# A change to a kernel

A Trainium2 kernel in Tile. Each change is traced through the code before it is run; then its result is given, and at the end why.

## The inputs

From the reference program:

~~~python
kernel_name = 'mk_adj_preln_d2_adj_64_8a1050'
~~~

The reference program's inputs, by name, type and shape:

~~~text
x: float32 [4096, 64]
adj: float32 [4096, 4096]
L0_gnn_weight: float32 [64, 64]
L0_gnn_bias: float32 [64]
L1_gnn_weight: float32 [64, 64]
L1_gnn_bias: float32 [64]
~~~

## The kernel

This version passes the check below. Parts that the changes do not touch are left out, as marked.

~~~python
import math
from contextlib import ExitStack
import numpy as np
import concourse.bass as bass
import concourse.tile as tile
from concourse import mybir
from concourse.masks import make_identity, make_lower_triangular
from concourse._compat import with_exitstack
F32 = mybir.dt.float32
BF16 = mybir.dt.bfloat16
F8 = mybir.dt.float8e4
AF = mybir.ActivationFunctionType
ALU = mybir.AluOpType
AX = mybir.AxisListType
PSUM = bass.MemoryType.PSUM
P = 128
LN_EPS = 1e-5
MIN_NORM = 1e-15
DEG_MIN = 1e-8
MAX_NEIGH = 100.0
CLIP2 = 2.0 * math.atanh(float(np.float32(1.0 - 1e-5)))
HALF_CLIP2 = float(np.float32(CLIP2 / 2.0))
CLIP2 = 2.0 * HALF_CLIP2
U_MIN = 2e-4
U_SLOPE = 2.0 * (2.0 / 3.0 - 8.0 / 15.0 * U_MIN)
Y_MIN = 2.0 ** -24
B_MIN = 1e-7
LN_SHIFT = 34
LN2 = math.log(2.0)
BIG = 128.0
W_SHIFT = 26
I32 = mybir.dt.int32
I16 = mybir.dt.int16
F8W = mybir.dt.float8e5
QB = 8
GRP = 16
CAND = 24
ELL = 8
EXTRA = 8
TAILW = CAND - ELL + EXTRA
SUB = 40
REST = 64
TB = 2
MAXT = 3
ROW1 = 4096.0
NH = 2
W8_SHIFT = 14
ONE = 14
LD = 3
DIG = 5
CNT0 = 288
MAX_DEG = 30
TANH_LOW = 0.09
TANH_C = [-1 / 3, 2 / 15, -17 / 315, 62 / 2835, -1382 / 155925, 21844 / 6081075]
TANH_TOP = 20.0
@with_exitstack
def dense_path(
    ctx: ExitStack,
    tc: tile.TileContext,
    x: bass.AP,
    adj: bass.AP,
    w0: bass.AP,
    b0: bass.AP,
    w1: bass.AP,
    b1: bass.AP,
    out: bass.AP,
):
    nc = tc.nc
    N, D = x.shape
    NB = N // P
    SB = 4
    SW = SB * P
    NS = NB // SB
    DA = D + 2
    x_v = x.rearrange("(b p) c -> p b c", p=P)
    out_v = out.rearrange("(b p) c -> p b c", p=P)
    const = ctx.enter_context(tc.tile_pool(name="const", bufs=1))
    maskp = ctx.enter_context(tc.tile_pool(name="mask", bufs=1))
    vp = ctx.enter_context(tc.tile_pool(name="vp", bufs=1, space=bass.MemoryType.DRAM))
    nc.scalar.preload_act_table_set("natural_log_exp_and_others")
    ident = const.tile([P, P], F32, name="ident")
    make_identity(nc, ident)
    ones = const.tile([P, P], F32, name="ones")
    nc.vector.memset(ones, 1.0)
    shp_c = const.tile([P, 1], F32, name="shp_c")
    nc.vector.memset(shp_c, 0.5 * LN_SHIFT * LN2)
    shm_c = const.tile([P, 1], F32, name="shm_c")
    nc.vector.memset(shm_c, -0.5 * LN_SHIFT * LN2)
    low_c = const.tile([P, 1], F32, name="low_c")
    nc.vector.memset(low_c, U_SLOPE * U_MIN)
    one_deg = const.tile([P, D + 3], BF16, name="one_deg")
    nc.vector.memset(one_deg, 0.0)
    nc.vector.memset(one_deg[:, D + 2 : D + 3], 1.0)
    ident_b = const.tile([P, P], BF16, name="ident_b")
    nc.vector.tensor_copy(ident_b, ident)
    w0_sb = const.tile([D, D], F32, name="w0_sb")
    nc.scalar.dma_start(out=w0_sb, in_=w0)
    w1_sb = const.tile([D, D], F32, name="w1_sb")
    nc.scalar.dma_start(out=w1_sb, in_=w1)
    b0_sb = const.tile([P, D], F32, name="b0_sb")
    nc.scalar.dma_start(out=b0_sb, in_=b0.partition_broadcast(P))
    b1_sb = const.tile([P, D], F32, name="b1_sb")
    nc.scalar.dma_start(out=b1_sb, in_=b1.partition_broadcast(P))
    def cols(t, n=D):
        return t.unsqueeze(2).to_broadcast([t.shape[0], t.shape[1], n])
    def layernorm_relu(pool, xin, h, sq):
        mean = pool.tile([P, NB], F32, name="ln_mean")
        ve = pool.tile([P, NB], F32, name="ln_ve")
        r = pool.tile([P, NB], F32, name="ln_r")
        t = pool.tile([P, NB], F32, name="ln_t")
        nc.vector.tensor_reduce(mean, xin, AX.X, ALU.add)
        nc.vector.tensor_scalar(mean, mean, 1.0 / D, None, ALU.mult)
        nc.vector.tensor_tensor(h, xin, cols(mean), ALU.subtract)
        nc.scalar.activation(sq, h, AF.Square)
        nc.vector.tensor_reduce(ve, sq, AX.X, ALU.add)
        nc.vector.tensor_scalar(ve, ve, 1.0 / D, LN_EPS, ALU.mult, ALU.add)
        nc.scalar.activation(r, ve, AF.Ln)
        nc.scalar.activation(r, r, AF.Exp, scale=-0.5)
        nc.vector.tensor_tensor(t, r, r, ALU.mult)
        nc.vector.tensor_tensor(t, t, ve, ALU.mult)
        nc.vector.tensor_scalar(t, t, -0.5, 1.5, ALU.mult, ALU.add)
        nc.vector.tensor_tensor(r, r, t, ALU.mult)
        nc.vector.scalar_tensor_tensor(h, h, 0.0, cols(r), ALU.max, ALU.mult)
    masks = [maskp.tile([P, NB, SW], F8, name=f"mask{s}") for s in range(NS)]
    v_dram = vp.tile([N, D], F32, name="v_dram")
    with ExitStack() as l0:
        keep = l0.enter_context(tc.tile_pool(name="keep", bufs=1))
        hb = keep.tile([P, NB, DA + 1], F32, name="hb")
        lhs = keep.tile([DA, N], F32, name="lhs")
        bv = keep.tile([P, NB], F32, name="bv")
        ab = keep.tile([P, NB], F32, name="ab")
        rb = keep.tile([P, NB], F32, name="rb")
        sg = keep.tile([P, NB], F32, name="sg")
        nsg = keep.tile([P, NB], F32, name="nsg")
        kap = keep.tile([P, NB], F32, name="kap")
        with tc.tile_pool(name="prep", bufs=1) as prep, tc.tile_pool(
            name="prep_ps", bufs=2, space=PSUM
        ) as pps:
            xin = prep.tile([P, NB, D], F32, name="xin")
            nc.sync.dma_start(out=xin, in_=x_v)
            h = prep.tile([P, NB, D], F32, name="h")
            sq = prep.tile([P, NB, D], F32, name="sq")
            x2 = prep.tile([P, NB], F32, name="x2")
            layernorm_relu(prep, xin, h, sq)
            nc.scalar.activation(sq, h, AF.Square)
            nc.vector.tensor_reduce(x2, sq, AX.X, ALU.add)
            nc.vector.tensor_scalar(bv, x2, -1.0, 1.0, ALU.mult, ALU.add)
            nc.vector.tensor_scalar(ab, bv, -1.0, None, ALU.mult)
            nc.vector.scalar_tensor_tensor(ab, bv, B_MIN, ab, ALU.max, ALU.max)
            nc.vector.reciprocal(rb, ab)
            nc.vector.tensor_scalar(sg, bv, 0.0, 2.0, ALU.is_ge, ALU.mult)
            nc.vector.tensor_scalar(sg, sg, -1.0, None, ALU.add)
            nc.vector.tensor_scalar(nsg, sg, -HALF_CLIP2, None, ALU.mult)
            nc.vector.tensor_scalar(kap, bv, MIN_NORM, 0.5, ALU.max, ALU.mult)
            nc.vector.tensor_tensor(kap, kap, rb, ALU.mult)
            nc.vector.tensor_tensor(hb[:, :, 0:D], h, cols(rb), ALU.mult)
            nc.vector.tensor_tensor(hb[:, :, D : D + 1], x2.unsqueeze(2), rb.unsqueeze(2), ALU.mult)
            nc.vector.tensor_copy(hb[:, :, D + 1 : D + 2], rb.unsqueeze(2))
            nc.vector.memset(hb[:, :, DA : DA + 1], 0.0)
            for g in range(NS):
                tp = pps.tile([P, SW], F32, name="tp")
                for k in range(SB):
                    nc.tensor.transpose(tp[0:DA, bass.ts(k, P)], hb[:, g * SB + k, 0:DA], ident)
                nc.scalar.copy(lhs[:, bass.ts(g, SW)], tp[0:DA, :])
        adjp = l0.enter_context(tc.tile_pool(name="adjp", bufs=4))
        work = l0.enter_context(tc.tile_pool(name="work", bufs=4))
        work3 = l0.enter_context(tc.tile_pool(name="work3", bufs=3))
        work2 = l0.enter_context(tc.tile_pool(name="work2", bufs=2))
        side = l0.enter_context(tc.tile_pool(name="side", bufs=2))
        fin = l0.enter_context(tc.tile_pool(name="fin", bufs=1))
        ps_u = l0.enter_context(tc.tile_pool(name="ps_u", bufs=2, space=PSUM))
        ps_a = l0.enter_context(tc.tile_pool(name="ps_a", bufs=2, space=PSUM))
        ps_g = l0.enter_context(tc.tile_pool(name="ps_g", bufs=2, space=PSUM))
        ps_m = l0.enter_context(tc.tile_pool(name="ps_m", bufs=2, space=PSUM))
        def group(s):
            hb2 = fin.tile([P, SB, DA], F32, name="hb2")
            blk = hb[:, bass.ts(s, SB), :]
            nc.vector.tensor_scalar(hb2[:, :, 0:D], blk[:, :, 0:D], -2.0, None, ALU.mult)
            nc.vector.tensor_copy(hb2[:, :, D : D + 1], blk[:, :, D + 1 : D + 2])
            nc.vector.tensor_copy(hb2[:, :, D + 1 : D + 2], blk[:, :, D : D + 1])
            tp = ps_m.tile([P, SW], F32, name="mi")
            for k in range(SB):
                nc.tensor.transpose(tp[0:DA, bass.ts(k, P)], hb2[:, k, :], ident)
            rhs = side.tile([DA, SW], F32, name="rhs")
            nc.scalar.copy(rhs, tp[0:DA, :])
            sp = ps_m.tile([P, SW], F32, name="mi")
            for k in range(SB):
                dg = fin.tile([P, P], F32, name="dg")
                b = s * SB + k
                nc.vector.tensor_scalar(dg, ident, sg[:, b : b + 1], None, ALU.mult)
                nc.tensor.matmul(sp[:, bass.ts(k, P)], lhsT=ones, rhs=dg, start=True, stop=True)
            sgb = side.tile([P, SW], BF16, name="sgb")
            nc.scalar.copy(sgb, sp)
            return {
                "rhs": rhs,
                "sgb": sgb,
                "g": ps_g.tile([P, SW], F32, name="g"),
            }
        def load(s, j):
            a_sb = adjp.tile([P, SB, P], F32, name="a_sb")
            nc.sync.dma_start(
                out=a_sb,
                in_=adj[bass.ts(s, SW), bass.ts(j, P)].rearrange("(b p) f -> p b f", p=P),
            )
            return a_sb
        def distance(t):
            j, gr = t["j"], t["gr"]
            u_ps = ps_u.tile([P, SW], F32, name="u_ps")
            nc.tensor.matmul(
                u_ps, lhsT=lhs[:, bass.ts(j, P)], rhs=gr["rhs"], start=True, stop=True
            )
            t["u"] = u = work.tile([P, SW], F32, name="u")
            t["q"] = q = work3.tile([P, SW], F32, name="q")
            t["d"] = d = work3.tile([P, SW], F32, name="d")
            t["r"] = r = work.tile([P, SW], F32, name="r")
            nc.vector.tensor_scalar(u, u_ps, U_MIN, None, ALU.max)
            nc.scalar.activation(d, u_ps, AF.Relu, bias=low_c, scale=-U_SLOPE)
            nc.vector.scalar_tensor_tensor(q, gr["sgb"], sg[:, j : j + 1], u, ALU.mult, ALU.add)
            nc.vector.scalar_tensor_tensor(q, q, Y_MIN, u, ALU.max, ALU.mult)
            nc.scalar.activation(q, q, AF.Ln, scale=2.0 ** -LN_SHIFT)
            nc.scalar.activation(r, q, AF.Exp, bias=shm_c, scale=-0.5)
            nc.scalar.activation(q, q, AF.Exp, bias=shp_c, scale=0.5)
        def sum_roots(t):
            nc.gpsimd.tensor_tensor(t["u"], t["u"], t["q"], ALU.add)
        def arcsinh(t):
            nc.scalar.activation(t["u"], t["u"], AF.Ln, bias=1.0, scale=2.0)
        def clip(t):
            j, u, q = t["j"], t["u"], t["q"]
            nc.vector.tensor_scalar(
                q, t["gr"]["sgb"], nsg[:, j : j + 1], HALF_CLIP2, ALU.mult, ALU.add
            )
            nc.vector.scalar_tensor_tensor(u, u, CLIP2, q, ALU.min, ALU.max)
        def weigh_edges(t):
            nc.gpsimd.tensor_tensor(t["r"], t["u"], t["r"], ALU.mult)
            nc.gpsimd.tensor_tensor(t["r"], t["r"], t["d"], ALU.add)
        def transpose(t):
            a_ps = ps_a.tile([P, SW], BF16, name="a_ps")
            upper = t["a"].bitcast(BF16)
            for k in range(SB):
                nc.tensor.transpose(a_ps[:, bass.ts(k, P)], upper[:, k, 1 : 2 * P : 2], ident_b)
            nc.scalar.activation(masks[t["s"]][:, t["j"], :], a_ps, AF.Copy, saturate=False)
        def aggregate(t):
            s, j, r = t["s"], t["j"], t["r"]
            at = masks[s][:, j, :]
            g = t["gr"]["g"][0 : DA + 1, :]
            nc.tensor.matmul(g, lhsT=one_deg, rhs=at, start=(j == 0), stop=False)
            nc.vector.tensor_tensor(r, at, r, ALU.mult)
            nc.tensor.matmul(g, lhsT=hb[:, j, :], rhs=r, start=False, stop=(j == NB - 1))
        def finish(s, gr):
            bs = bass.ts(s, SB)
            gs = fin.tile([DA + 1, SW], F32, name="gs")
            nc.scalar.copy(gs, gr["g"][0 : DA + 1, :])
            gp = ps_m.tile([P, SW], F32, name="mi")
# ... lines 254 to 256 left out
            gc = fin.tile([P, SB, DA + 1], F32, name="gc")
            nc.vector.tensor_copy(gc, gpv)
            kd = fin.tile([P, SB], F32, name="kd")
            av = fin.tile([P, SB], F32, name="av")
            dt = fin.tile([P, SB], F32, name="dt")
            tmp = fin.tile([P, SB, D], F32, name="tmp")
# ... lines 263 to 280 left out
            tp = ps_m.tile([P, SW], F32, name="mi")
            for k in range(SB):
                nc.tensor.transpose(tp[0:D, bass.ts(k, P)], tmp[:, k, :], ident)
            at = fin.tile([DA + 1, SW], F32, name="gs")
            nc.scalar.copy(at[0:D, :], tp[0:D, :])
            tr = ps_m.tile([P, SW], F32, name="mi")
# ... lines 287 to 326 left out
    l1 = ctx.enter_context(tc.tile_pool(name="l1", bufs=1))
    x1 = l1.tile([P, NB, D], F32, name="x1")
    sup = l1.tile([P, NB, 2 * D], BF16, name="sup")
    sup3 = l1.tile([P, NB, D], BF16, name="sup3")
    tri_f = l1.tile([P, P], F32, name="tri_f")
    make_lower_triangular(nc, tri_f, val=1.0, diag=False)
    nc.vector.scalar_tensor_tensor(tri_f, ident, -BIG, tri_f, ALU.mult, ALU.add)
    before = l1.tile([P, P], BF16, name="before")
    nc.vector.tensor_copy(before, tri_f)
    rest = l1.tile([P, P], BF16, name="rest")
    nc.vector.tensor_scalar(rest, tri_f, -1.0, 1.0, ALU.mult, ALU.add)
    w_c = l1.tile([P, 1], F32, name="w_c")
    nc.vector.memset(w_c, -(BIG + W_SHIFT) * LN2)
    pair = l1.tile([P, D], F32, name="pair")
    nc.vector.tensor_tensor(pair, ident[:, 0:D], ident[:, D : 2 * D], ALU.add)
    rows = l1.tile([P, NB], mybir.dt.int32, name="rows")
    nc.gpsimd.iota(rows, pattern=[[P, NB]], base=0, channel_multiplier=1)
    with tc.tile_pool(name="mid", bufs=1) as mid, tc.tile_pool(name="mid2", bufs=2) as mid2, tc.tile_pool(
        name="mid_ps", bufs=2, space=PSUM
    ) as mps:
        nc.sync.dma_start(out=x1, in_=x_v)
        h = mid.tile([P, NB, D], F32, name="h1")
        sq = mid.tile([P, NB, D], F32, name="sq1")
        vn = mid.tile([P, NB], F32, name="vn")
        th = mid.tile([P, NB], F32, name="th")
        v_all = mid.tile([P, NB, D], F32, name="v_all")
# ... lines 353 to 369 left out
        for g in range(NS):
            bs = bass.ts(g, SB)
            tp = mps.tile([P, SW], F32, name="tp1")
            for k in range(SB):
                nc.tensor.transpose(tp[0:D, bass.ts(k, P)], h[:, g * SB + k, :], ident)
            ht = mid2.tile([D, SW], F32, name="ht")
            nc.scalar.copy(ht, tp[0:D, :])
            sp = mps.tile([P, SB, D], F32, name="sp1")
# ... lines 378 to 381 left out
            res = mid2.tile([P, SB, D], F32, name="res")
# ... lines 383 to 389 left out
    wk = ctx.enter_context(tc.tile_pool(name="wk", bufs=8))
    fk = ctx.enter_context(tc.tile_pool(name="fk", bufs=2))
    def write(s, o_ps, pool):
        bs = bass.ts(s, SB)
        ot = fk.tile([P, SW], F32, name="ot")
        nc.scalar.mul(ot, o_ps, 2.0**W_SHIFT)
        rp = pool.tile([P, SW], F32, name=f"t{s % 4}")
# ... lines 397 to 401 left out
        o_sb = fk.tile([P, SB, D], F32, name="o_sb")
        nc.vector.tensor_tensor(o_sb, rpv, x1[:, bs, :], ALU.add)
        nc.sync.dma_start(out=out_v[:, bs, :], in_=o_sb)
    for half in range(2):
        with tc.tile_pool(name=f"ps_t{half}", bufs=1, space=PSUM) as ps_t, tc.tile_pool(
            name=f"ps_o{half}", bufs=1, space=PSUM
        ) as ps_o:
            groups = range(half * 4, half * 4 + 4)
            t_ps = {s: ps_t.tile([P, SW], F32, name=f"t{s % 4}") for s in groups}
            o_ps = {s: ps_o.tile([P, SW], F32, name=f"o{s % 4}") for s in groups}
# ... lines 412 to 425 left out
            with tc.manual_schedule():
                prev = None
                for j in reversed(range(NB)):
                    for s in groups:
# ... lines 430 to 436 left out
                        )
                    if prev is not None:
                        gather(*prev)
                    ws = {}
                    for s in groups:
                        ws[s] = wk.tile([P, SW], BF16, name="w")
# ... lines 443 to 468 left out
):
    nc = tc.nc
    N, D = x.shape
    NB = N // P
    NQ = NB // QB
    QR = QB * P
    DT = D + 1
    JH = NB // NH
    HC = N // NH
    NG = N // GRP
    GB = P // GRP
    NSL = 2 * ELL + MAXT * TB
    SB = 4
    SW = SB * P
# ... lines 483 to 485 left out
    def nodes(v, b, n):
        h, j = divmod(b, JH)
        return v[:, h, j : j + n, :]
    dram = ctx.enter_context(tc.tile_pool(name="dram", bufs=1, space=bass.MemoryType.DRAM))
    tab_d = dram.tile([N, DT], F32, name="tab_d")
    hp_d = dram.tile([P, NB, 3 * DT], BF16, name="hp_d")
    tl_d = [dram.tile([QB, P, TAILW], F32, name=f"tl_d{q}") for q in range(NQ)]
    ta_d = [dram.tile([P, SUB], F32, name=f"ta_d{q}") for q in range(NQ)]
    flag_d = dram.tile([1, 1], I32, name="flag_d")
    tab_v = tab_d.rearrange("(p b) c -> p b c", b=NB)
    with ExitStack() as fast:
        fast.enter_context(tc.block(name="lists", schedule_with_timeline_sim=True))
        const = fast.enter_context(tc.tile_pool(name="const", bufs=1))
        maskp = fast.enter_context(tc.tile_pool(name="mask", bufs=1))
        nc.scalar.preload_act_table_set("natural_log_exp_and_others")
        ident = const.tile([P, P], F32, name="ident")
        make_identity(nc, ident)
        ident_b = const.tile([P, P], BF16, name="ident_b")
        nc.vector.tensor_copy(ident_b, ident)
        shp_c = const.tile([P, 1], F32, name="shp_c")
        nc.vector.memset(shp_c, 0.5 * LN_SHIFT * LN2)
        shm_c = const.tile([P, 1], F32, name="shm_c")
        nc.vector.memset(shm_c, -0.5 * LN_SHIFT * LN2)
        w_c = const.tile([P, 1], F32, name="w_c")
        nc.vector.memset(w_c, (W8_SHIFT + 1) * LN2)
        b0_sb = const.tile([P, D], F32, name="b0_sb")
        nc.scalar.dma_start(out=b0_sb, in_=b0.partition_broadcast(P))
        b1_sb = const.tile([P, D], F32, name="b1_sb")
        nc.scalar.dma_start(out=b1_sb, in_=b1.partition_broadcast(P))
        w0_sb = const.tile([D, D], F32, name="w0_sb")
        nc.scalar.dma_start(out=w0_sb, in_=w0)
        w1_sb = const.tile([D, D], F32, name="w1_sb")
        nc.scalar.dma_start(out=w1_sb, in_=w1)
        w1n_sb = const.tile([D, D], F32, name="w1n_sb")
        nc.vector.tensor_scalar(w1n_sb, w1_sb, -1.0, None, ALU.mult)
        tri = const.tile([P, P], BF16, name="tri")
        ones_b = const.tile([P, P], BF16, name="ones_b")
        nc.vector.memset(ones_b, 1.0)
        last = const.tile([P, P], F8W, name="last")
        part_i = const.tile([P, 1], I32, name="part_i")
        nc.gpsimd.iota(part_i, pattern=[[0, 1]], base=0, channel_multiplier=1)
        grp_i = const.tile([P, 1], I32, name="grp_i")
        nc.vector.tensor_scalar(grp_i, part_i, GB - 1, None, ALU.bitwise_and)
        grp = const.tile([P, 1], F32, name="grp")
        nc.vector.tensor_copy(grp, grp_i)
        col8_i = const.tile([P, GB], I32, name="col8_i")
        nc.gpsimd.iota(col8_i, pattern=[[1, GB]], base=0, channel_multiplier=0)
        gm = const.tile([P, GB], F32, name="gm")
        nc.vector.tensor_scalar(gm, col8_i, grp, None, ALU.is_equal)
        pw_i = const.tile([P, 1], I32, name="pw_i")
# ... lines 536 to 538 left out
        pk = const.tile([P, 2, 32], BF16, name="pk")
        nc.vector.memset(pk, 0.0)
        nc.vector.tensor_scalar(pk[:, 0, 0:GB], gm, pw_i.bitcast(F32), None, ALU.mult)
        gn = const.tile([1, CNT0 + NH * 32], BF16, name="gn")
        ones_r = const.tile([1, P], BF16, name="ones_r")
        nc.vector.memset(ones_r, 1.0)
        ones_c = const.tile([P, 1], F32, name="ones_c")
        nc.vector.memset(ones_c, 1.0)
        row_b = const.tile([P, 1], F32, name="row_b")
        nc.vector.tensor_copy(row_b, part_i)
        nc.vector.tensor_scalar(row_b, row_b, ROW1, ROW1 - NG, ALU.mult, ALU.add)
        row128 = const.tile([P, P], BF16, name="row128")
        full = const.tile([P, NQ, 6], F32, name="full")
        nc.vector.memset(full, 0.0)
        bv = const.tile([P, NB], F32, name="bv")
        kap = const.tile([P, NB], F32, name="kap")
        srb = const.tile([P, NB], F32, name="srb")
        deg = const.tile([P, NB], F32, name="deg")
        ell_v = const.tile([P, NB, ELL], F32, name="ell_v")
        ell_i = const.tile([P, NB, ELL], I32, name="ell_i")
        tail_i = const.tile([P, NB, TB], I32, name="tail_i")
        tail_r = const.tile([P, NB, TB], F32, name="tail_r")
        acc = const.tile([P, NB, D], F32, name="acc")
        nc.scalar.copy(acc, b1_sb.unsqueeze(1).to_broadcast([P, NB, D]))
        def cols(t, n=D):
            return t.unsqueeze(2).to_broadcast([t.shape[0], t.shape[1], n])
        def layernorm_relu(pool, xin, h, sq):
            nb = xin.shape[1]
            mean = pool.tile([P, nb], F32, name="ln_mean")
            ve = pool.tile([P, nb], F32, name="ln_ve")
            r = pool.tile([P, nb], F32, name="ln_r")
            t = pool.tile([P, nb], F32, name="ln_t")
# ... lines 571 to 583 left out
        def tanh_over(pool, s):
            rn, n, th, p = (pool.tile(list(s.shape), F32, name=f"th_{k}") for k in "rntp")
# ... lines 586 to 592 left out
            nc.vector.tensor_tensor(n, s, rn, ALU.mult)
            nc.vector.tensor_scalar(n, n, TANH_TOP, None, ALU.min)
            nc.scalar.activation(n, n, AF.Exp, scale=2.0)
            nc.vector.tensor_scalar(th, s, TANH_LOW, None, ALU.min)
            nc.vector.tensor_scalar(p, th, TANH_C[-1], None, ALU.mult)
            for c in reversed(TANH_C[:-1]):
# ... lines 599 to 608 left out
        masks = [maskp.tile([P, NB, QR], F8W, name=f"mask{q}") for q in range(NQ)]
        adjp = fast.enter_context(tc.tile_pool(name="adjp", bufs=1))
        room = adjp.tile([P, LD * HC], F32, name="room")
        lst = fast.enter_context(tc.tile_pool(name="lst", bufs=1))
        prep = fast.enter_context(tc.tile_pool(name="prep", bufs=1))
        late2 = masks[NQ - 2].bitcast(F32).rearrange("p b c -> p (b c)")[:, 16 * QR // 4 :]
        gn_i = late2[0:1, 0:NG].bitcast(I32)
        nc.gpsimd.iota(
# ... lines 617 to 650 left out
        )
        late = masks[NQ - 1].bitcast(F32).rearrange("p b c -> p (b c)")
        def part(at, n):
            return late[:, at : at + NB * n].rearrange("p (b c) -> p b c", c=n)
# ... lines 655 to 658 left out
        x2 = prep.tile([P, NB], F32, name="x2")
        ab = prep.tile([P, NB], F32, name="ab")
        sg = prep.tile([P, NB], F32, name="sg")
# ... lines 662 to 673 left out
        nc.gpsimd.dma_start(out=tab_v, in_=tab)
        hp = masks[NQ - 2].bitcast(BF16).rearrange("p b c -> p (b c)")[:, 0 : NB * 3 * DT]
        hp = hp.rearrange("p (b n c) -> p b n c", n=3, c=DT)
        for n in range(3):
# ... lines 678 to 681 left out
        gp = fast.enter_context(tc.tile_pool(name="gp", bufs=2))
        blk = fast.enter_context(tc.tile_pool(name="blk", bufs=1))
        blk2 = fast.enter_context(tc.tile_pool(name="blk2", bufs=2))
        yp = fast.enter_context(tc.tile_pool(name="yp", bufs=3))
        mid = fast.enter_context(tc.tile_pool(name="mid", bufs=1))
        ps_a = fast.enter_context(tc.tile_pool(name="ps_a", bufs=2, space=PSUM))
        ps_w = fast.enter_context(tc.tile_pool(name="ps_w", bufs=2, space=PSUM))
        ps_t = fast.enter_context(tc.tile_pool(name="ps_t", bufs=1, space=PSUM))
        ps_o = fast.enter_context(tc.tile_pool(name="ps_o", bufs=1, space=PSUM))
        ps_s = fast.enter_context(tc.tile_pool(name="ps_s", bufs=1, space=PSUM))
        ps_m = fast.enter_context(tc.tile_pool(name="ps_m", bufs=1, space=PSUM))
        EARLY = {"middle":30,"search":30,"fetch_words":30,"tail_rows":30,"differ":30,"weigh":30,"total":30,"total_tail":30,"ell_lists":30,"tail_split":20,"tail_first":20,"tail_second":20,"gather":30,"fetch":30}
# ... lines 694 to 696 left out
        def bf(at, n):
            return room[:, at : at + n // 2].bitcast(BF16)
        W3 = 3 * D
        sup, o = [], 0
        for c, (_, nb, _) in enumerate(sums):
# ... lines 702 to 714 left out
        def load(rb, h, n):
# ... lines 716 to 723 left out
            a_ps = ps_a.tile([P, QB, P], BF16, name="a_ps")
# ... lines 725 to 737 left out
        def pack(rb, h, n):
            q, b = divmod(rb, QB)
            if h == 0 and n == 0:
                st["words", rb] = ps_w.tile([P, SW], F32, name="words")
# ... lines 742 to 762 left out
        def fetch_words(rb):
            st["wsb", rb] = lst.tile([P, NG], F32, name="wsb")
            nc.scalar.copy(st["wsb", rb], st["words", rb][:, 0:NG])
            if rb % 2 == 0:
                st["cn", rb // 2] = lst.tile([P, 2, NH * 32], F32, name="cn")
            nc.scalar.copy(
                st["cn", rb // 2][:, rb % 2, :], st["words", rb][:, CNT0 : CNT0 + 32 * NH]
            )
        def counts(rb):
            cn = st["cn", rb // 2].bitcast(I32).rearrange("p r (h f) -> p (r h) f", h=NH)
            dg = lst.tile([P, 2 * NH, P // 32, 32], I32, name="dg")
# ... lines 774 to 777 left out
            db = st["db", rb // 2] = lst.tile([P, 2 * NH, P], BF16, name="db")
# ... lines 779 to 785 left out
        def seeds(rb):
            q, b = divmod(rb, QB)
            db = st["db", rb // 2]
            rp = ps_t.tile([P, NH, 2, P], BF16, name="t")
# ... lines 790 to 792 left out
            rt = lst.tile([P, NH, 2 * P], BF16, name="rt")
            nc.scalar.copy(rt, rp.rearrange("p h r i -> p h (r i)"))
            t = ps_t.tile([P, NH, 2 * P], F32, name="t")
# ... lines 796 to 803 left out
        def search(rb):
            q, b = divmod(rb, QB)
            if b == 0:
                st["cand", q] = lst.tile([P, QB, CAND], F32, name="cand")
            src = st["wsb", rb]
            for r in range(CAND // 8):
                top = st["cand", q][:, b, r * 8 : r * 8 + 8]
                nc.vector.max(out=top, in_=src)
                if r < CAND // 8 - 1:
                    nc.vector.match_replace(
                        out=src, in_to_replace=top, in_values=src, imm_value=0.0
                    )
        def ell_lists(rb, nb):
# ... lines 817 to 819 left out
            ci = lst.tile([P, 4, ELL], I32, name="ci4")[:, 0:nb]
            e = lst.tile([P, 4, ELL], I32, name="e4")[:, 0:nb]
            kk = lst.tile([P, 4, ELL], F32, name="kk4")[:, 0:nb]
            t = lst.tile([P, 4, ELL], F32, name="t4")[:, 0:nb]
# ... lines 824 to 830 left out
        def tail_split(q):
# ... lines 832 to 836 left out
            NC = QB * CAND
            scr = blk.tile([P, NSL, DT], F32, name="d").rearrange("p s c -> p (s c)")
# ... lines 839 to 862 left out
            ex = lst.tile([P, QB, EXTRA], F32, name="ex")
# ... lines 864 to 868 left out
            tl = lst.tile([P, QB, TAILW], F32, name="tl")
            NL = CAND - ELL
# ... lines 871 to 877 left out
        def tail_first(q):
            ti = lst.tile([P, 8 * TAILW], F32, name="tl")
# ... lines 880 to 882 left out
            ta = lst.tile([P, SUB], F32, name="ta")
# ... lines 884 to 891 left out
            tac = lst.tile([P, 4, SUB // 4], F32, name="tac")
            nc.vector.tensor_copy(tac, ta.rearrange("p (m k) -> p k m", k=4))
            nc.sync.dma_start(out=ta_d[q], in_=tac.rearrange("p k m -> p (k m)"))
        def tail_second(q):
            M = SUB // 4
            GW = P // 8
            tb_i = lst.tile([4 * QB, GW * M], F32, name="tb_i")
# ... lines 899 to 904 left out
            tb = lst.tile([4 * QB, REST], F32, name="tb")
# ... lines 906 to 913 left out
            lt = lst.tile([32, REST], F32, name="lt")
            nc.vector.transpose(lt, tb)
            lv = lt.rearrange("p (s t n b) -> p s n b t", s=2, t=TB, n=2)
            li = lst.tile([P, QB, TB], I32, name="li")
# ... lines 918 to 925 left out
        def fetch(u):
            rb = u["ell"]
            hi = blk2.tile([P, 2, DT], F32, name="hi")
            u["hi"] = hi[:, :, 1:DT]
            nc.scalar.dma_start(out=hi, in_=tab_v[:, rb : rb + 2, :])
            if u["tail"]:
                t0, nt = u["tail"]
                u["mr"] = blk.tile([P, MAXT * TB, P], F32, name="mr")
                half = u["mr"].rearrange("p b c -> p (b c)").bitcast(BF16)
# ... lines 935 to 938 left out
        def gather(u):
            rb = u["ell"]
            g = u["g"] = gp.tile([P, NSL, DT], F32, name="g")
            idx = [ell_i[:, rb + b, s : s + 1] for b in range(2) for s in range(ELL)]
            if u["tail"]:
                t0, nt = u["tail"]
                idx += [tail_i[:, t0 + b, t : t + 1] for b in range(nt) for t in range(TB)]
            for k, i in enumerate(idx):
# ... lines 947 to 953 left out
        def tail_rows(u):
            if not u["tail"]:
                return
            t0, nt = u["tail"]
            nb = nt * TB
            oh = u["oh"] = blk.tile([P, MAXT * TB, P], BF16, name="oh")
# ... lines 960 to 968 left out
            mp = ps_m.tile([P, MAXT * TB, P], BF16, name="mi")
# ... lines 970 to 973 left out
            sel = u["sel"] = ps_s.tile([P, MAXT * TB, DT], F32, name="sel")
# ... lines 975 to 984 left out
        def differ(u):
            g, rb, ns = u["g"], u["ell"], u["ns"]
            d = u["d"] = blk.tile([P, NSL, DT], F32, name="d")
            nc.vector.tensor_tensor(
# ... lines 989 to 993 left out
            w = u["w"] = blk.tile([P, NSL], F32, name="w")
# ... lines 995 to 1006 left out
            rj = u["rj"] = blk.tile([P, NSL], F32, name="rj")
            wn = w[:, 0:ns]
            nc.scalar.activation(rj[:, 0:ns], wn, AF.Abs)
            s1 = u["s1"] = blk.tile([P, NSL], F32, name="s1")
            s2 = u["s2"] = blk.tile([P, NSL], F32, name="s2")
# ... lines 1012 to 1016 left out
        def weigh(u, stage):
            d, ns = u["d"], u["ns"]
            if stage == 0:
                for n in ("u", "q_", "r", "dd"):
                    u[n] = blk.tile([P, NSL], F32, name=n)
# ... lines 1022 to 1024 left out
            if stage == 0:
                d2 = d[:, 0:ns, D]
                nc.vector.tensor_reduce(d2, u["g"][:, 0:ns, 1:DT], AX.X, ALU.add)
                nc.vector.tensor_tensor(uu, rj, d2, ALU.mult)
                nc.vector.tensor_scalar(dd, uu, U_MIN, -U_SLOPE, ALU.min, ALU.mult)
                nc.vector.tensor_scalar(uu, uu, U_MIN, None, ALU.max)
                nc.vector.tensor_tensor(qq, s1, uu, ALU.add)
# ... lines 1032 to 1038 left out
            else:
                nc.vector.scalar_tensor_tensor(uu, uu, CLIP2, s2, ALU.min, ALU.max)
                nc.vector.tensor_tensor(r, uu, r, ALU.mult)
                nc.vector.scalar_tensor_tensor(r, dd, U_SLOPE * U_MIN, r, ALU.add, ALU.add)
                nc.vector.tensor_tensor(r, r, rj, ALU.mult)
        def total(u):
            d, rb, ns, r = (u[k] for k in ("d", "ell", "ns", "r"))
            q, b = divmod(rb, QB)
            if b == 0:
                st["y", q] = yp.tile([P, QB, DT], F32, name="y")
            if ns > E2:
                t0, nt = u["tail"]
                mr = u["mr"]
                for k in range(nt * TB):
                    nc.scalar.activation(
                        mr[:, k, :], u["oh"][:, k, :], AF.Copy, scale=r[:, E2 + k : E2 + k + 1]
                    )
                ag = u["ag"] = ps_s.tile([P, MAXT * TB, DT], F32, name="sel")
                for k in range(nt * TB):
                    nc.tensor.matmul(
                        ag[:, k // TB, :], lhsT=mr[:, k, :], rhs=d[:, E2 + k, :],
                        start=(k % TB == 0), stop=(k % TB == TB - 1),
                    )
            re = r[:, 0:E2]
            nc.vector.scalar_tensor_tensor(
                re, ell_v[:, rb : rb + 2].rearrange("p b s -> p (b s)"), 0.0, re,
                ALU.is_gt, ALU.mult,
            )
            nc.vector.tensor_tensor(d[:, 0:E2], d[:, 0:E2], cols(re, DT), ALU.mult)
            sv = d[:, 0:E2].rearrange("p (b s) c -> p b s c", b=2)
            for n in (4, 2, 1):
                dst = sv[:, :, 0:n] if n > 1 else st["y", q][:, b : b + 2, :].unsqueeze(2)
                nc.vector.tensor_tensor(dst, sv[:, :, 0:n], sv[:, :, n : 2 * n], ALU.add)
        def total_tail(u):
            if u["tail"]:
                t0, nt = u["tail"]
                q, b = divmod(t0, QB)
                y = st["y", q][:, b : b + nt, :]
                nc.vector.tensor_tensor(y, y, u["ag"][:, 0:nt], ALU.add)
        def transposed(src, ht):
            n = src.shape[1]
            tp = ps_o.tile([P, SW], F32, name="o")
            for k in range(n):
                nc.tensor.transpose(tp[0:D, bass.ts(k, P)], src[:, k, :], ident)
            nc.scalar.copy(ht[:, 0 : n * P], tp[0:D, 0 : n * P])
        def middle(m, stage):
            b0, nb = groups[m]
            bs = slice(b0, b0 + nb)
            y = st["y", b0 // QB][:, b0 % QB : b0 % QB + nb, :]
            v = y[:, :, 0:D]
            hq, xq = (
                t[:, 0 : nb * D].rearrange("p (b c) -> p b c", b=nb) for t in hx[m % 2]
            )
            if stage == 0:
                if m == 0:
                    nc.vector.memset(ones_f, 1.0)
                hi = hx[m % 2][0][:, 0 : nb * DT].rearrange("p (b c) -> p b c", b=nb)
                nc.sync.dma_start(out=hi, in_=tab_v[:, bs, :])
                hi = hi[:, :, 1:DT]
                nc.sync.dma_start(out=xq, in_=nodes(x_v, b0, nb))
                kd = mid.tile([P, QB], F32, name="kd")[:, 0:nb]
                ka = mid.tile([P, QB], F32, name="ka")[:, 0:nb]
                nc.vector.tensor_scalar(kd, deg[:, bs], DEG_MIN, None, ALU.max)
                nc.vector.reciprocal(kd, kd)
                nc.vector.tensor_tensor(kd, kd, kap[:, bs], ALU.mult)
                nc.vector.tensor_tensor(ka, kd, bv[:, bs], ALU.mult)
                nc.vector.tensor_tensor(kd, kd, y[:, :, D], ALU.mult)
                nc.vector.tensor_tensor(v, v, cols(ka), ALU.mult)
                nc.vector.tensor_tensor(hi, hi, cols(kd), ALU.mult)
                nc.vector.tensor_tensor(v, v, hi, ALU.subtract)
            elif stage == 1:
                ht = hx[m % 2][0][0:D, :]
                sp = st["sp", m] = ps_t.tile([P, QB, D], F32, name="t")
                nc.tensor.matmul(
                    sp[:, 0:nb, :],
                    lhsT=ones_f,
                    rhs=b0_sb[D : D + 1].unsqueeze(1).to_broadcast([1, nb, D]),
                    start=True,
                    stop=True,
                )
                for g in range(0, nb, SB):
                    n = min(SB, nb - g)
                    transposed(v[:, g : g + n, :], ht)
                    for k in range(n):
                        nc.tensor.matmul(
                            sp[:, g + k, :], lhsT=ht[:, bass.ts(k, P)], rhs=w0_sb,
                            start=False, stop=True, skip_group_check=True,
                        )
            elif stage == 2:
                vn = mid.tile([P, QB], F32, name="vn")[:, 0:nb]
                sp = st["sp", m][:, 0:nb, :]
                nc.scalar.activation(hq, sp, AF.Square)
                nc.vector.tensor_reduce(vn, hq, AX.X, ALU.add)
                th = tanh_over(mid, vn)
                nc.vector.tensor_tensor(v, sp, cols(th), ALU.mult)
                nc.vector.tensor_tensor(xq, xq, v, ALU.add)
                layernorm_relu(mid, xq, v, hq)
                nc.vector.tensor_tensor(acc[:, bs, :], acc[:, bs, :], xq, ALU.add)
            else:
                c = [m in s[2] for s in sums].index(True)
                for g in range(0, nb, SB):
                    n = min(SB, nb - g)
                    ht = ht_w
                    transposed(v[:, g : g + n, :], ht[:, P:])
                    h, j = divmod(b0 + g, JH)
                    todo = [
                        (b0 + g + k, ht[:, bass.ts(k, P)], ht[:, bass.ts(k + 1, P)])
                        for k in range(n)
                        if j + k
                    ]
                    if j == 0:
                        nc.scalar.copy(ht_first, ht[:, P : 2 * P])
                        if h == 0:
                            nc.vector.memset(ht_shift[:, 0:1], 0.0)
                    if j + n == JH:
                        if h:
                            nc.scalar.copy(ht_shift[:, 0:1], ht_shift[:, P : P + 1])
                        nc.scalar.copy(ht_shift[:, 1:], ht[:, n * P : (n + 1) * P])
                        todo.append((b0 + g + n, ht_shift[:, 0:P], ht_first))
                        if h:
                            todo.append((NB + 1, ht_shift[:, 1:], None))
                    sp = ps_t.tile([P, 6, D], F32, name="t")
                    for k, (_, one, two) in enumerate(todo):
                        nc.tensor.matmul(
                            sp[:, k, :], lhsT=one, rhs=w1_sb, start=True, stop=two is None
                        )
                        if two is not None:
                            nc.tensor.matmul(
                                sp[:, k, :], lhsT=two, rhs=w1n_sb, start=False, stop=True
                            )
                    if b0 + g + n < NB:
                        nc.scalar.copy(ht[:, 0:P], ht[:, n * P : (n + 1) * P])
                    nt = len(todo)
                    at0 = todo[0][0] - 1 - sums[c][0]
                    dst = sup[c][:, at0 : at0 + nt, :]
                    left = sp[:, 0:nt, :]
                    res = hx[m % 2][0][:, 0 : nt * D].rearrange("p (b c) -> p b c", c=D)
                    for k in range(3):
                        part = dst[:, :, k * D : k * D + D]
                        nc.scalar.copy(part, left)
                        if k < 2:
                            nc.vector.tensor_tensor(res, left, part, ALU.subtract)
                        left = res
        def step(q, j):
            m = masks[q].bitcast(I16).rearrange("p (h j) i -> p h j i", h=NH)
            nc.vector.tensor_tensor(m[:, :, j, :], m[:, :, j, :], m[:, :, j - 1 if j else JH - 1, :], ALU.add)
        def collect(c, p, n):
            b0, nb, _ = sums[c]
            end = c == len(sums) - 1
            o = ps_a.tile([P, 2, 2 * P], F32, name="a_ps")
            for k in range(2):
                for j in range(nb):
                    nc.tensor.matmul(
                        o[:, k, 0:W3],
                        lhsT=masks[p][:, b0 + j, bass.ts(2 * n + k, P)],
                        rhs=sup[c][:, j, :],
                        start=(j == 0),
                        stop=(j == nb - 1 and not end),
                    )
                if end:
                    nc.tensor.matmul(
                        o[:, k, 0:W3], lhsT=last, rhs=sup[c][:, nb, :], start=False, stop=True
                    )
            red = lst.tile([P, 2, D], F32, name="wsb")
            nc.vector.tensor_reduce(
                red, o[:, :, 0:W3].rearrange("p k (n c) -> p k c n", n=3), AX.X, ALU.add
            )
            a = acc[:, p * QB + 2 * n : p * QB + 2 * n + 2, :].rearrange("p k c -> p (k c)")
            nc.vector.scalar_tensor_tensor(
                a, red.rearrange("p k c -> p (k c)"), 2.0**-W8_SHIFT, a, ALU.mult, ALU.add
            )
        def write(p, n):
            b = p * QB + n * SB
            nc.sync.dma_start(out=nodes(out_v, b, SB), in_=acc[:, b : b + SB, :])
        plan = []
        def at(when, fn, *args):
            plan.append((when, len(plan), fn, args))
        T0, TLOAD = 6.0, 7.0
        TLOADED = T0 + TLOAD * NB
        def loaded(rb):
            return T0 + TLOAD * (rb + 1)
        for rb in range(NB):
            for n in range(4):
                t = T0 + TLOAD * (rb + n / 4)
                at(t, load, rb, n // 2, n % 2)
                at(t + TLOAD / 4 * 1.3, pack, rb, n // 2, n % 2)
            at(loaded(rb) + 1.0, fetch_words, rb)
            at(loaded(rb) + 2.0, search, rb)
            if rb % 2:
                at(loaded(rb) + 5.5, counts, rb - 1)
                at(loaded(rb) + 8.0, seeds, rb - 1)
                nl = 2 if rb < QB else 4
                if (rb + 1) % nl == 0:
                    at(loaded(rb) + 5.0, ell_lists, rb + 1 - nl, nl)
        for q in range(NQ):
            t = loaded(q * QB + QB - 1) + 6.0
            at(t, tail_split, q)
            at(t + 12.0, tail_first, q)
            at(t + 20.0, tail_second, q)
        tails = {4: (0, 3), 5: (3, 3), 6: (6, 2)}
        for q in range(1, NQ):
            for n, (b, m) in enumerate(((0, 3), (3, 3), (6, 2))):
                tails[4 + 3 * q + n] = (q * QB + b, m)
        units = [{"ell": 2 * n, "tail": tails.get(n)} for n in range(NB // 2)]
        t = 46.0
        u_fetch = 0.0
        SH = 6.0
        ready, todo = {}, []
        for n, u in enumerate(units):
            lists = u["ell"] + 2 if u["ell"] < QB else (u["ell"] // 4 + 1) * 4
            start = max(t, loaded(lists - 1) + 6.0)
            took = 1.26 * (E2 + (u["tail"][1] * TB if u["tail"] else 0))
            t = start + took
            at(u_fetch, fetch, u)
            at(start, gather, u)
            z = start + SH
            u_fetch = z + 3.0
            at(z, tail_rows, u)
            at(z + 1.0, differ, u)
            at(z + 4.0, weigh, u, 0)
            at(z + 5.0, weigh, u, 1)
            at(z + 6.0, weigh, u, 2)
            at(z + 7.0, total, u)
            at(z + 8.0, total_tail, u)
            for k, (m, z0) in enumerate(todo):
                at(max(z, TLOADED + 4.0 + 12.0 * m) + z0, middle, m, k % 4)
            todo = []
            for m, (g0, nb) in enumerate(groups):
                if u["tail"] and m not in ready and g0 + nb <= sum(u["tail"]):
                    todo += [(m, z0) for z0 in (1.5, 4.5, 5.5, 7.5)]
                    ready[m] = t + 30.0
        for k, (m, z0) in enumerate(todo):
            at(z + 9.0 + z0, middle, m, k % 4)
        made = {}
        for p in range(NQ):
            t = loaded(p * QB + QB - 1) + 12.0
            for j in range(JH - 1):
                at(t, step, p, j)
                t += 3.0
            made[p] = t + 2.0
        pairs = sorted(
            (max([ready[m] for m in sums[c][2]] + [made[p]]), c, p)
            for c in range(len(sums))
            for p in range(NQ)
        )
        t = TLOADED
        left = {p: len(sums) for p in range(NQ)}
        for when, c, p in pairs:
            t = max(t, when)
            left[p] -= 1
            for n in range(QB // 2):
                at(t, collect, c, p, n)
                t += max(1.0, 0.2 * sums[c][1])
                if left[p] == 0 and n % 2:
                    at(t, write, p, n // 2)
        base = tc.cur_priority
        for when, _, fn, args in sorted(plan, key=lambda e: e[:2]):
            early = EARLY.get(fn.__name__, 0.0)
            tc.cur_priority = base + int(1000 * max(when - early, 0.0))
            fn(*args)
        tc.cur_priority = base + 1000000
        fm = mid.tile([P, 1], F32, name="fm")
        nc.vector.tensor_reduce(fm, full, AX.XY, ALU.max)
        nc.vector.tensor_scalar(fm, fm, 1.0, None, ALU.is_ge)
        fp = ps_m.tile([P, 1], F32, name="mi")
        nc.tensor.matmul(fp[0:1, :], lhsT=fm, rhs=ones_c, start=True, stop=True)
        fi = mid.tile([1, 1], I32, name="fi")
        nc.vector.tensor_copy(fi, fp[0:1, :])
        nc.sync.dma_start(out=flag_d, in_=fi)
    full_lists = nc.values_load(flag_d[0:1, 0:1])
    with tc.If(full_lists > 0):
        dense_path(tc, x, adj, w0, b0, w1, b1, out)
_INS = ["x", "adj", "L0_gnn_weight", "L0_gnn_bias", "L1_gnn_weight", "L1_gnn_bias"]
def kernel(**inputs):
    import concourse.bacc as _bacc
    from concourse.bass_utils import run_bass_kernel_spmd as _run
    nc = _bacc.Bacc("TRN2", target_bir_lowering=False, num_devices=1)
    arrays, args = {}, []
    for name in _INS:
        a = np.ascontiguousarray(inputs[name])
        arrays[f"in_{name}"] = a
        args.append(
            nc.dram_tensor(f"in_{name}", a.shape, mybir.dt.from_np(a.dtype), kind="ExternalInput").ap()
        )
    args.append(nc.dram_tensor("out_0", (4096, 64), F32, kind="ExternalOutput").ap())
    with tile.TileContext(nc) as tc:
        kernel_body(tc, *args)
    r = _run(nc, [arrays], core_ids=[0])
    return r.results[0]["out_0"]
~~~

## The check

Each version is built for the chip and then run in the instruction-level simulator with its race detector on. The run must end, and the outputs must be finite and agree with the reference within bounds. A version can fail by a data race, a semaphore race, a deadlock, NaN or inf, wrong values, a read of memory that it has not written, or a refusal by the build. The simulator fills memory that was never written with NaN and refuses most reads of bytes that still belong to an earlier tile. Tile gives a tile its slot at its first write; tiles of one tag take their slots in the order in which the code first writes them, while other ready work may be reordered; a deadlock over slots is found when the kernel is built.

## Change 1, to the kernel above

~~~diff
--- before.py
+++ after.py
@@ -42,6 +42,7 @@
 REST = 64
 TB = 2
 MAXT = 3
+FIRST_TAIL = 3
 ROW1 = 4096.0
 NH = 2
 W8_SHIFT = 14
@@ -1235,15 +1236,15 @@
             at(t, tail_split, q)
             at(t + 12.0, tail_first, q)
             at(t + 20.0, tail_second, q)
-        tails = {4: (0, 3), 5: (3, 3), 6: (6, 2)}
-        for q in range(1, NQ):
+        tails = {}
+        for q in range(NQ):
             for n, (b, m) in enumerate(((0, 3), (3, 3), (6, 2))):
-                tails[4 + 3 * q + n] = (q * QB + b, m)
+                tails[FIRST_TAIL + 3 * q + n] = (q * QB + b, m)
         units = [{"ell": 2 * n, "tail": tails.get(n)} for n in range(NB // 2)]
         t = 46.0
         u_fetch = 0.0
         SH = 6.0
-        ready, todo = {}, []
+        ready, todo, tails_done = {}, [], 0
         for n, u in enumerate(units):
             lists = u["ell"] + 2 if u["ell"] < QB else (u["ell"] // 4 + 1) * 4
             start = max(t, loaded(lists - 1) + 6.0)
@@ -1263,8 +1264,10 @@
             for k, (m, z0) in enumerate(todo):
                 at(max(z, TLOADED + 4.0 + 12.0 * m) + z0, middle, m, k % 4)
             todo = []
+            if u["tail"]:
+                tails_done = sum(u["tail"])
             for m, (g0, nb) in enumerate(groups):
-                if u["tail"] and m not in ready and g0 + nb <= sum(u["tail"]):
+                if m not in ready and g0 + nb <= min(u["ell"] + 2, tails_done):
                     todo += [(m, z0) for z0 in (1.5, 4.5, 5.5, 7.5)]
                     ready[m] = t + 30.0
         for k, (m, z0) in enumerate(todo):
~~~

### Trace

1. The hunks, in order.
- Hunk 1 adds `FIRST_TAIL = 3`, a Python constant with no buffer.
- Hunk 2 rebuilds `tails`. The keys go from 4..15 to 3..14 with the same values. This decides which unit carries which tail, so it touches the reads of `tail_i` and `tail_r`, the tags `mr`, `oh`, `mi`, `sel`, `g`, `d`, `y`, and the plan times. It also adds `tails_done = 0`.
- Hunk 3 updates `tails_done` and queues `middle` under `g0 + nb <= min(u["ell"] + 2, tails_done)`. This touches `y`, `hx`, `acc`, `sup` and `ready`.

No engine, dtype or shape changes. The tails move to other units, and with them the tracing order of the plan.

2. Constants. The output is (4096, 64), so NB = 32, NQ = 4, and there are 16 units with `ell` = 0, 2, ..., 30. `loaded(rb)` = 13 + 7·rb. `E2` is defined in left-out lines. `gather` lists 2·ELL = 16 indices ahead of the tail indices, `total` reads tails from `E2 + k`, and NSL = 16 + 6, so E2 = 16. `took` is 20.16 without a tail, 27.72 with nt = 3 and 25.2 with nt = 2.

The plan is traced by `sorted(plan, key=lambda e: e[:2])`, so `when` fixes program order. Dependencies come from the access history of each tile in that order. A read traced before a write is not made to wait for that write.

3. New tails by unit:
- 3:(0,3), 4:(3,3), 5:(6,2)
- 6:(8,3), 7:(11,3), 8:(14,2)
- 9:(16,3), 10:(19,3), 11:(22,2)
- 12:(24,3), 13:(27,3), 14:(30,2)
- Unit 15 has none.

4. Is `tail_i` written before `gather` reads it? The read is `idx += [tail_i[:, t0 + b, t : t + 1] ...]`, traced at `start`. The write lines are left out. The printed chain runs `tail_split`, `tail_first` (stores `ta_d[q]`) and `tail_second`, which ends in `lt`, `lv` and `li = lst.tile([P, QB, TB], I32, name="li")`. That is one quarter's slice of `tail_i`, whose shape is `[P, NB, TB]` in I32. No other printed function allocates that shape.

`tail_second(q)` is traced at loaded(8q+7) + 26, which is 88, 144, 200 and 256.

Starts, from `max(t, loaded(lists - 1) + 6.0)`:
- n=0: max(46, 26) = 46, t = 66.16.
- n=1: max(66.16, 40) = 66.16, t = 86.32.
- n=2: 86.32, t = 106.48.
- n=3: max(106.48, 68) = 106.48, which is after 88. t = 134.2.
- n=4: 134.2. n=5: 161.92.
- n=6: 187.12, after 144. n=7: 214.84. n=8: 242.56.
- n=9: 267.76, after 200. n=10: 295.48. n=11: 323.2.
- n=12: 348.4, after 256. n=13: 376.12. n=14: 403.84. n=15: 429.04.

The `loaded` bound reaches at most loaded(31) + 6 = 236 and never binds. Every tail gather follows its `tail_second`, with the smallest margin 18.48 at unit 3.

5. `fetch` runs earlier, at `u_fetch`, which is the previous unit's z + 3. For unit 3 that is 86.32 + 6 + 3 = 95.32, still past 88. For unit 6 it is 170.92 against 144, for unit 9 251.56 against 200, and for unit 12 332.2 against 256. Whatever the left-out lines of `fetch` take from the tail lists has been traced already.

`fetch` also allocates `mr` (one slot) at the previous z + 3, while the previous `total` uses its own `mr` at z + 7. The lines after `half = u["mr"]...bitcast(BF16)` are left out. The spacing between consecutive tail units keeps the same form. The first tail unit follows a unit with no `mr`, and unit 15 allocates none, so no new slot wait appears.

6. Does `total_tail` add into `y` rows that `total` has already written? The write is `dst = ... st["y", q][:, b : b + 2, :]` at z + 7, a plain overwrite of rows `ell` and `ell`+1. The read-modify-write is `nc.vector.tensor_tensor(y, y, u["ag"][:, 0:nt], ALU.add)` at z + 8 on rows t0..t0+nt−1. After `total` of unit n, rows below 2n + 2 are written. The condition is t0 + nt ≤ 2n + 2:
- n=3: 3 ≤ 8. n=4: 6 ≤ 10. n=5: 8 ≤ 12.
- n=6: 11 ≤ 14. n=7: 14 ≤ 16. n=8: 16 ≤ 18.
- n=9: 19 ≤ 20. n=10: 22 ≤ 22. n=11: 24 ≤ 24.
- n=12: 27 ≤ 26 is false.
- n=13: 30 ≤ 28 is false.
- n=14: 32 ≤ 30 is false.

With the old keys the last quarter gave n=13: 27 ≤ 28, n=14: 30 ≤ 30 and n=15: 32 ≤ 32, all exact or better. The shift by one breaks all three.

7. Unit 12 in detail. `ell` = 24, so q = 3 and b = 0. `total` at 348.4 + 13 = 361.4 allocates `st["y", 3] = yp.tile([P, QB, DT], F32, name="y")` and writes rows 0 and 1. The key exists, so tracing raises no error.

`total_tail` at 362.4 has t0 = 24 and nt = 3, and reads `st["y", 3][:, 0:3, :]`. Row 2 (block 26) is first written by unit 13's `total` at 389.12.

`yp` has `bufs=3` and one tag. Tiles for q = 0, 1, 2 take the three slots, and the tile for q = 3 is the fourth, so it reuses a slot. Row 2 of that slot, 65 floats or 260 bytes a partition, still belongs to an earlier `y` tile. The simulator refuses that read.

Were it allowed, unit 13's `total` would overwrite row 2 and lose the tail sum. Unit 13 likewise reads rows 4 and 5 before unit 14 writes them, and unit 14 reads rows 6 and 7 before unit 15.

8. Does the slot for the q = 3 tile come free, or does the build deadlock first? It needs the last reader of an earlier `y` tile to finish. `groups` is left out. Every group inside quarter 0 has g0 + nb ≤ 8, so it is queued by unit 5 (min(12, 8) = 8) and traced in unit 6 at max(193.12, 234 + 12m) + z0, where TLOADED = 230. For m up to 9 that is below 350, before 361.4. These `middle` stages depend on nothing from unit 12, so the slot is released and the first write proceeds.

9. The new `middle` condition. At unit 14 the bound is min(30, 32) = 30, so a group ending at 32 waits. At unit 15 the bound is min(32, 32) = 32, and the trailing loop traces the group at z + 9 + z0, after `total` at z + 7. Every m gets a `ready` entry, and `middle` reads only rows that `total` has written. This guard covers `middle` only; `at(z + 8.0, total_tail, u)` is unconditional.

10. Forecast. The list reads close in steps 4 and 5, and the slot and `middle` questions in steps 8 and 9. The fault in step 7 lies in program order and is met on every schedule. `total_tail` of unit 12 reads row 2 of a recycled `y` slot before any write under the new tile. The refused read is expected first, ahead of the wrong values that the lost tail sums would give.

Verdict before the run: it reads memory that it has not written, or goes out of bounds (chance of passing: 3 in 100).

### Result

The version read memory that it had not written, or went out of bounds.

~~~text
RuntimeError: Attempt to read data for sbuf tensor y_6548 (id: 450) accessed memory that's potentially conflicting with
  - y_1071 (line 1049, id: 98)
~~~

## Trying a fix

Steps 6 and 7 found it: `y_6548` is the recycled fourth `y` tile, `y_1071` the earlier owner. The repair tried here gives each tail a unit whose `total` completes its rows. Deferring `total_tail` would hold the single `sel` slot. `ready` should likewise cover the planned `middle`.

~~~diff
--- before.py
+++ after.py
@@ -1240,5 +1240,5 @@
         for q in range(NQ):
             for n, (b, m) in enumerate(((0, 3), (3, 3), (6, 2))):
-                tails[FIRST_TAIL + 3 * q + n] = (q * QB + b, m)
+                tails[max(FIRST_TAIL + 3 * q + n, (q * QB + b + m + 1) // 2 - 1)] = (q * QB + b, m)
         units = [{"ell": 2 * n, "tail": tails.get(n)} for n in range(NB // 2)]
         t = 46.0
@@ -1270,5 +1270,5 @@
                 if m not in ready and g0 + nb <= min(u["ell"] + 2, tails_done):
                     todo += [(m, z0) for z0 in (1.5, 4.5, 5.5, 7.5)]
-                    ready[m] = t + 30.0
+                    ready[m] = max(t + 30.0, TLOADED + 12.0 + 12.0 * m)
         for k, (m, z0) in enumerate(todo):
             at(z + 9.0 + z0, middle, m, k % 4)
~~~

Keys become 3 to 11 and 13 to 15, all distinct; the last three pieces need rows 27, 30 and 32, against 28, 30 and 32 written. Unit 12 carries no tail. The `ready` bound places `collect` after stage 3 of `middle`, at most 241.5 + 12m or soon after its unit. The left-out `groups` and `sums`, and slot use later in the run, remain the risk; a pass is likely. Chance of passing: 85 in 100.

The patched version passed the check.

The run confirms that the `tails` line cures the fault; the patched version was not run on a chip. The last quarter returns to keys 13 to 15, so unit 12 loses its tail and that part of the earlier start is given up. The `ready` bound was not tested alone. It raises `ready` for any group in quarter 0, where `t + 30.0` is at most 217.12 against a bound of at least 242, but whether that moves any `collect` rests on the left-out `groups` and `sums`, so that hunk is not proven.

## Why change 1 failed

The deciding rule comes from the code: t0+nt ≤ 2n+2, since the add of unit n may cover only rows of `y` that some `total` has already overwritten. The refusal itself is the simulator's. Before the change, the keys 13 to 15 of the last quarter protected these lines.

A chip would be harmed too (not run): the later `total` overwrites the row, so any nonzero tail sums of blocks 26 and 28 to 31 are lost.

The trace in hindsight. Step 6 decided it with the test t0+nt ≤ 2n+2, and step 7 carried it to the reused `y` slot; both hold.

Some steps rested on left-out lines. Step 2 inferred E2 = 16, step 4 inferred that `tail_second` writes `tail_i`, step 5 relied on the unseen body of `fetch` for `mr`, and step 8 bounded m without seeing `groups`.

The first result settles the slot doubts of steps 5 and 8 as far as the build goes, because the kernel built and ran as far as the read of `y`. The overwritten tail sums of step 7 have the same cause and cannot arise in the patched version, where each tail's rows are written before its add.

To carry over. When a change moves work items between units of a time-sorted plan, check for every unit, through the last, that each read-modify-write covers only rows already overwritten in trace order. A guard added for one consumer of a tile does not cover its other consumers.
